# A change to a kernel

A Trainium2 kernel in raw Bass. Each change is traced through the code before it is run; then its result is given, and at the end why.

## The inputs

From the reference program:

~~~python
kernel_name = 'mk_conv_seq_d2_conv_nhwc64_f43b41'
~~~

The reference program's inputs, by name, type and shape:

~~~text
x: float32 [8, 64, 64, 64]
L0_conv_wf: float32 [64, 8]
L0_conv_bf: float32 [8]
L0_conv_wg: float32 [64, 8]
L0_conv_bg: float32 [8]
L0_conv_wh: float32 [64, 64]
L0_conv_bh: float32 [64]
L0_conv_gamma: float32 []
L1_conv_Wq: float32 [64, 64]
L1_conv_bq: float32 [64]
L1_conv_Wk: float32 [64, 64]
L1_conv_bk: float32 [64]
L1_conv_Wv: float32 [64, 64]
L1_conv_bv: float32 [64]
L1_conv_gamma: float32 [1]
~~~

## The kernel

This version passes the check below. Parts that the changes do not touch are left out, as marked.

~~~python
from contextlib import ExitStack
import concourse.bass as bass
from concourse import mybir
F32 = mybir.dt.float32
F16 = mybir.dt.float16
BF16 = mybir.dt.bfloat16
I32 = mybir.dt.int32
ALU = mybir.AluOpType
ACT = mybir.ActivationFunctionType
AX_X = mybir.AxisListType.X
ds = bass.ds
P = 128
BANK = 512
EXPONENT_BITS = 0x7F800000
HALF_TOP = 14
def attention_pair_kernel(nc, x, wf, bf, wg, bg, wh, bh, gamma0, wq, bq, wk, bk, wv, bv, gamma1, out):
    B, H, W, C = x.shape
    N = H * W
    CK = wf.shape[1]
    T = N // P
    C1 = C + 1
    NQ = N // BANK
    CH = 2 * BANK
    NCH = N // CH
    BPC = CH // P
    KS = 4 * CK
    KM = KS + 2
    HIGH = 2 * KS
    KX = HIGH + KS + 1
    UP = 12
    MAX_UP = 15
    GFW = 2 * CK
    PW = GFW + C
    TR = BANK // P
    RND = T // TR
    RT = T // BPC
    ATN = N // BANK
    ATS = T * ATN
    U0 = 8
    U1 = 2 * NCH
    LAG0 = 4
    LAG1 = 7
    STEPS0, STEPS1 = NCH * T, T * NCH
    FREE_ST, FREE_A, FREE_E0, FREE_S1, FREE_E1 = 2, 4, U0, 2, U1
    FREE = 1
    EARLY = U0 // 4
    LAST = T - U0
    MROW_AT = LAST + 2
    TURN_AT = 7
    DELAY = 1
    SUMS = 4
    SQ = CH // SUMS
    GROUP = 4
    ADDS = T // GROUP * (GROUP - 1) - 1
    TILES = BPC * ATN
# ... lines 56 to 59 left out
    with ExitStack() as ctx:
        def sb(name, shape, dt):
            return ctx.enter_context(nc.sbuf_tensor(name, shape, dt))
        def sem(name):
            return ctx.enter_context(nc.semaphore(name))
        score_banks = ctx.enter_context(nc.psum_tensor("score_banks", [P, 4, BANK], F32))
        sum_banks = ctx.enter_context(nc.psum_tensor("sum_banks", [P, 4, BANK], F32))
# ... lines 67 to 107 left out
        e_whole = sb("e_whole", [P, U1, CH], F32)
        o_tr = sb("o_tr", [P, NCH, BANK], F32)
        q_split = sb("q_split", [P, N], F16)
        k_high = sb("k_high", [P, N], F16)
        k_low = sb("k_low", [P, N], F16)
        v1 = sb("v1", [P, T, C], F32)
        v_scaled = sb("v_scaled", [P, 2, NCH, C], F32)
        no_bias = sb("no_bias", [P, 1], F32)
        bound = sb("bound", [P, 1], F32)
        pow2 = sb("pow2", [P, 1], F32)
        inv_pow2 = sb("inv_pow2", [P, 1], F32)
        up = sb("up", [P, 1], F32)
        down1 = sb("down1", [P, 1], F32)
        down = sb("down", [P, 1], F32)
        neg_down = sb("neg_down", [P, 1], F32)
        chunk_max = sb("chunk_max", [P, 2, NCH], F32)
        exp_bias = sb("exp_bias", [P, U1], F32)
        row_max1 = sb("row_max1", [P, 2], F32)
        below_max = sb("below_max", [P, 2, NCH], F32)
        chunk_w = sb("chunk_w", [P, 2, NCH], F32)
        part_sum = sb("part_sum", [P, 2, NCH], F32)
        part_scr = sb("part_scr", [P, NCH], F32)
        row_sum1 = sb("row_sum1", [P, 2], F32)
        inv_sum1 = sb("inv_sum1", [P, 2], F32)
        norm_w = sb("norm_w", [P, 2, NCH], F32)
        w_in, x_loaded, y_stored = sem("w_in"), sem("x_loaded"), sem("y_stored")
        ident_zero, stack_zero, ident_f, ident_ready, const_ready = sem("ident_zero"), sem("stack_zero"), sem("ident_f"), sem("ident_ready"), sem("const_ready")
        w_ready = sem("w_ready")
        xt_ps, xt_act, xt_dve = ([sem(f"{n}_{layer}") for layer in range(2)] for n in ("xt_ps", "xt_act", "xt_dve"))
        pj_ps, pj_act, pj_dve = sem("pj_ps"), sem("pj_act"), sem("pj_dve")
        high_ready, low_ready, g_stacked, f_stacked = sem("high_ready"), sem("low_ready"), sem("g_stacked"), sem("f_stacked")
# ... lines 139 to 141 left out
        a_ready, a_used = sem("a_ready"), sem("a_used")
        max_split, mrow_ps, mrow_sb = sem("max_split"), sem("mrow_ps"), sem("mrow_sb")
        st_ready, exp0_done, pv0_done = sem("st_ready"), sem("exp0_done"), sem("pv0_done")
        att0_ready, x_mid_ready = sem("att0_ready"), sem("x_mid_ready")
        bound_sent, bound_ps, w1s_ready = sem("bound_sent"), sem("bound_ps"), sem("w1s_ready")
        v1_ps, v1_sb = sem("v1_ps"), sem("v1_sb")
        qk_ps, high_done, low_done = sem("qk_ps"), sem("high_done"), sem("low_done")
        k_copied = [sem(f"k_copied_{j}") for j in range(NCH)]
        s_ready, bias_ready, exp1_done, pv1_done = sem("s_ready"), sem("bias_ready"), sem("exp1_done"), sem("pv1_done")
        below_ready, chunk_w_ready, y_ready = sem("below_ready"), sem("chunk_w_ready"), sem("y_ready")
        dve_step = sem("dve_step")
        h_weighted, v0_full, v0_copied, d0_copied, turned0 = sem("h_weighted"), sem("v0_full"), sem("v0_copied"), sem("d0_copied"), sem("turned0")
        e_added = sem("e_added")
        v_scaled_ready = sem("v_scaled_ready")
        o_act, o_dve, o_ps = sem("o_act"), sem("o_dve"), sem("o_ps")
        block = ctx.enter_context(nc.Block())
        N_W = 14
        def wait_x_tr(eng, image, layer, r=RT - 1):
            eng.wait_ge(xt_act[layer], image * RT + r + 1)
            eng.wait_ge(xt_dve[layer], image * RT + r + 1)
        def loads(image, early=False):
            return image + 1 if early else image * 2
        g_cols = g_tr[:, :, :].rearrange("k a n -> k (a n)")
        def on_pool(i):
            return i % GROUP != GROUP - 1
        def adds_with(i):
            return max((GROUP - 1) * (i // GROUP) + i % GROUP, 1)
        def half_of_blocks(r, odd):
            return x_tr[0:C, r * CH:(r + 1) * CH].rearrange("c (k a n) -> c k a n", a=2, n=P)[:, :, odd, :]
        def half_of_chunk(slot, odd):
            return e_whole[:, slot, :].rearrange("p (k a n) -> p k a n", a=2, n=P)[:, :, odd, :]
        @block.sync
        def _(sp):
            def load(image, first_block):
                sp.dma_start(x_in[:, first_block:first_block + T, :], x_t[image]).then_inc(x_loaded, 16)
            for col, w_, b_ in ((0, wg, bg), (CK, wf, bf), (GFW, wh, bh)):
                n = w_.shape[1]
                sp.dma_start(w0[0:C, col:col + n], w_).then_inc(w_in, 16)
                sp.dma_start(w0[C:C1, col:col + n], b_.unsqueeze(0)).then_inc(w_in, 16)
            load(0, 0)
            for k, w_, b_ in ((0, wq, bq), (1, wk, bk)):
                sp.dma_start(w1[0:C, k, :], w_).then_inc(w_in, 16)
                sp.dma_start(w1[C:C1, k, :], b_.unsqueeze(0)).then_inc(w_in, 16)
            sp.dma_start(w1v[0:C, :], wv).then_inc(w_in, 16)
            sp.dma_start(w1v[C:C1, :], bv.unsqueeze(0)).then_inc(w_in, 16)
            sp.dma_start(gammas[:, 0:1], gamma0.partition_broadcast(P)).then_inc(w_in, 16)
            sp.dma_start(gammas[:, 1:2], gamma1.partition_broadcast(P)).then_inc(w_in, 16)
# ... lines 189 to 192 left out
            with sp.Fori(0, B) as image:
# ... lines 194 to 198 left out
                for j in range(NCH):
                    cols = slice(j * CH, (j + 1) * CH)
                    for part, done in ((k_high, high_done), (k_low, low_done)):
                        sp.wait_ge(done, 2 * (image * NQ + (j + 1) * (CH // BANK)))
                        sp.dma_start(part[0:C, cols], part[C:P, cols]).then_inc(k_copied[j], 16)
                for j in range(NCH):
                    sp.wait_ge(y_ready, image * NCH + j + 1 + FREE)
                    sp.dma_start(out_t[image, :, j * BPC:(j + 1) * BPC, :],
                                 x_mid[:, j * BPC:(j + 1) * BPC, :]).then_inc(y_stored, 16)
# ... lines 208 to 236 left out
            def stack_g(image):
                pool.wait_ge(fg_abs_ready, image + 1)
                pool.sem_inc(pool_go, 1)
                nc.gpsimd.partition_all_reduce(fg_top[:, :], fg_abs[:, :], P,
                                               bass.bass_isa.ReduceOp.max).then_inc(fg_top_ready, 1)
                for half, (part, ready) in enumerate(((fg_high, high_ready), (fg_low, low_ready))):
                    pool.wait_ge(ready, image + 1)
                    src = part[:, :, 0, :].unsqueeze(2).to_broadcast([P, T, 2, CK])
                    one = ones_h[:, :].unsqueeze(2).unsqueeze(3).to_broadcast([P, T, 2, CK])
                    for col in (0, HIGH):
                        dst = g_stack[:, :, col:col + KS].rearrange("p t (r a c) -> p t r a c", r=2, a=2)[:, :, :, half, :]
                        nc.gpsimd.tensor_tensor(dst, src, one, ALU.mult).then_inc(g_stacked, 1)
            def add_probs(image, q, i):
                step = image * NCH * T + q * T + i
                acc = e_sum[:, q % 2, :]
                if i == 0:
                    return
                pool.wait_ge(exp0_done, step + 1 + FREE_ST)
                if i == 1:
                    pool.wait_ge(pv0_done, (image * NCH + max(q - 1, 0)) * T + FREE_E0)
                    nc.gpsimd.tensor_tensor(acc, e_whole[:, 0, :], e_whole[:, 1, :], ALU.add).then_inc(e_added, 1)
                    return
                pool.wait_ge(e_added, (image * NCH + q) * ADDS + adds_with(i) - 1)
                nc.gpsimd.tensor_tensor(acc, acc, e_whole[:, i % U0, :], ALU.add).then_inc(e_added, 1)
            def residual(image, q):
                pool.wait_ge(x_loaded, 16 * (2 * image + 3))
                pool.wait_ge(y_stored, (image * NCH + FREE) * 16)
                pool.wait_ge(att0_ready, image * NCH + q + 1 + FREE)
                nc.gpsimd.tensor_tensor(x_mid[:, q * BPC:(q + 1) * BPC, :], att0[:, :, :],
                                        x_in[:, (q + 1) * BPC:(q + 2) * BPC, :], ALU.add).then_inc(x_mid_ready, 1)
# ... lines 267 to 279 left out
        def _(pe):
            def transposes(image, layer, src):
                for r in range(RT):
                    if layer == 1:
                        pe.wait_ge(x_mid_ready, image * NCH + r + 1 + FREE)
                        pe.wait_ge(pj_act if r % 2 == 0 else pj_dve, (image + 2) * (RND // 2) + (RND - 4 + r) // 2 + 1)
                    for k in range(BPC // 2):
                        t = r * BPC + 2 * k
                        mm = nc.tensor.transpose(score_banks[:, r, k * P:(k + 1) * P],
                                                 src[:, t:t + 2, :].rearrange("p a c -> p (a c)"), ident[:, :])
                    mm.then_inc(xt_ps[layer], 1)
# ... lines 291 to 303 left out
            def transpose_stacks(image, rounds=range(NCH)):
                for r in rounds:
                    for src, stacked, used, ready, which in ((f_stack, f_stacked, ft_sb, ft_ps, 0),
                                                             (g_stack, g_stacked, gt_sb, gt_ps, 1)):
                        if r == 0:
                            pe.wait_ge(stacked, (image + 1) * 4)
                        if r >= 2:
                            pe.wait_ge(used, image * NCH + r - 1)
                        bank = sum_banks[:, 2 * (r % 2) + which, :].bitcast(F16)
                        for k in range(BPC):
                            mm = nc.tensor.transpose(bank[:, k * P:(k + 1) * P], src[:, r * BPC + k, :], ident_h[:, :])
                        mm.then_inc(ready, 1)
            def max_pass_tiles(ahead, blk, js, banks=2):
                image, par, q = ahead
                for j in js:
                    pe.wait_ge(a_used, image * ATS + q * TILES + blk * ATN + j + 1 + FREE_A - banks)
                    nc.tensor.matmul(sum_banks[:, (2 + j % banks) % 4, :],
                                     g_tr[HIGH:KX, par, q * CH + blk * P:q * CH + (blk + 1) * P],
                                     f_tr[HIGH:KX, par, j * BANK:(j + 1) * BANK], start=True, stop=True).then_inc(a_ready, 1)
            def max_rows(image, q):
                step = image * NCH * T + q * T + MROW_AT
                pe.wait_ge(max_split, image * NCH + q + 1)
                pe.wait_ge(exp0_done, step - 1 + 1 + FREE_ST)
                half = 2 * ((MROW_AT + 1) % 2)
                for k in range(BPC):
                    mm = nc.tensor.matmul(score_banks[0:KM, half + k // 4, (k % 4) * P:(k % 4 + 1) * P],
                                          c_stack[:, (q + 1) % 2, k, :], ident_h[:, :], start=True, stop=True)
                mm.then_inc(mrow_ps, 1)
            def first_max_rows():
                pe.wait_ge(a_used, TILES + EARLY * ATN + FREE_A)
                pe.wait_ge(max_split, 1)
                for k in range(BPC):
                    mm = nc.tensor.matmul(score_banks[0:KM, k // 4, (k % 4) * P:(k % 4 + 1) * P],
                                          c_stack[:, 0, k, :], ident_h[:, :], start=True, stop=True)
                mm.then_inc(mrow_ps, 1)
            def scores0(image, par, q, i, ahead=None, blk=None, js=()):
                pe.wait_ge(exp0_done, image * NCH * T + q * T + i + 1)
                for h in range(2):
                    mm = nc.tensor.matmul(score_banks[:, 2 * (i % 2) + h, :], f_tr[0:KM, par, i * P:(i + 1) * P],
                                          g_tr[0:KM, par, q * CH + h * BANK:q * CH + (h + 1) * BANK],
                                          start=True, stop=True)
                    if h == 1:
                        mm.then_inc(st_ready, 1)
                    if js:
                        max_pass_tiles(ahead, blk, js[h:h + 1])
            def open_sums(banks):
                for j in range(banks):
                    nc.tensor.matmul(sum_banks[:, j, :], zeros[:, :],
                                     zeros[:, :].unsqueeze(1).to_broadcast([P, BANK // P, P]), start=True, stop=True,
                                     skip_group_check=True)
            def values0(image, par, q, i):
                pe.wait_ge(exp0_done, image * NCH * T + q * T + i + 1 + FREE_ST)
                if i == 0:
                    pe.wait_ge(v0_copied, image * NCH + q + FREE)
                for half in range(2):
                    mm = nc.tensor.matmul(sum_banks[half * C:(half + 1) * C, 0, :], proj[:, par, i, GFW:PW],
                                          e_whole[:, i % U0, half * BANK:(half + 1) * BANK], start=i == 0, stop=i == T - 1,
                                          skip_group_check=True)
                if i == T - 1:
                    mm.then_inc(v0_full, 1)
                    return
                if on_pool(i):
                    mm.then_inc(pv0_done, 1)
                    return
                if i == GROUP - 1:
                    pe.wait_ge(d0_copied, image * NCH + q + FREE)
                sum_of(e_whole[:, i % U0, :], i == GROUP - 1, False).then_inc(pv0_done, 1)
            def last_sums0(image, q):
                sum_of(e_whole[:, (T - 1) % U0, :], False, False)
                pe.wait_ge(e_added, (image * NCH + q + 1) * ADDS)
                sum_of(e_sum[:, q % 2, :], False, True).then_inc(pv0_done, 1)
            def sum_of(terms, first, final):
                for c in range(SUMS):
                    rows = slice(c * (P // SUMS), (c + 1) * (P // SUMS))
                    mm = nc.tensor.matmul(sum_banks[rows, 1, 0:SQ], ones_w[:, :], terms[:, c * SQ:(c + 1) * SQ],
                                          start=first, stop=final, skip_group_check=True)
                return mm
            def turn0(image, q, step):
                pe.wait_ge(exp0_done, step - 1 + 1 + FREE_ST)
                pe.wait_ge(v0_copied, image * NCH + q + 1 + FREE)
                for k in range(BANK // P):
                    nc.tensor.transpose(score_banks[:, 0, k * P:(k + 1) * P], v_sb[:, k * P:(k + 1) * P], ident[:, :])
                pe.wait_ge(d0_copied, image * NCH + q + 1 + FREE)
                for k in range(SQ // P):
                    mm = nc.tensor.transpose(score_banks[:, 1, k * P:(k + 1) * P], d_sb[:, k * P:(k + 1) * P], ident[:, :])
                mm.then_inc(turned0, 1)
            def after(image, par, q):
                return (image, par, q) if q < NCH else (image + 1, 1 - par, q - NCH)
            def chunk0(image, par, q):
                if q == 0:
                    pe.wait_ge(exp1_done, image * STEPS1 + FREE_S1)
                pe.wait_ge(mrow_sb, image * NCH + q + 1)
                for i in range(T):
                    tiles = range(2 * (i % 4), 2 * (i % 4) + 2)
                    if q == 0 and i == 0:
                        pe.wait_ge(y_ready, image * NCH + FREE)
                    if q > 0 and i == TURN_AT + 1:
                        pe.wait_ge(att0_ready, image * NCH + q + FREE)
                    if i == MROW_AT + 1:
                        pe.wait_ge(mrow_sb, image * NCH + q + 2)
                    if i < LAST:
                        scores0(image, par, q, i, after(image, par, q + 1), EARLY + i // 4, tiles)
                    else:
                        scores0(image, par, q, i, after(image, par, q + 2), (i - LAST) // 4, tiles)
                    if i == MROW_AT:
                        max_rows(image, q)
                    if q == 0 or i > TURN_AT:
                        if i >= LAG0:
                            values0(image, par, q, i - LAG0)
                    elif i < LAG0:
                        values0(image, par, q - 1, T - LAG0 + i)
                    elif i == LAG0:
                        last_sums0(image, q - 1)
                    else:
                        values0(image, par, q, i - LAG0 - DELAY)
                        if i == TURN_AT:
                            turn0(image, q - 1, image * NCH * T + q * T + i)
                            values0(image, par, q, i - LAG0)
            def scores1(image, i, k, u):
                pe.wait_ge(exp1_done, image * STEPS1 + k + 1)
                for h in range(2):
                    col = (u % NCH) * CH + h * BANK
                    bank = score_banks[:, 2 * (u % 2) + h, :]
                    nc.tensor.matmul(bank, q_split[:, ds(i * P, P)], k_high[:, col:col + BANK], start=True, stop=False)
                    mm = nc.tensor.matmul(bank, q_split[:, ds(i * P, P)], k_low[:, col:col + BANK],
                                          start=False, stop=True)
                mm.then_inc(s_ready, 1)
            def values1(image, t, u):
                t, u = t + u // U1, u % U1
                i, j = t * 2 + u // NCH, u % NCH
                if j == 0:
                    pe.wait_ge(v_scaled_ready, image * T + i + 1)
                pe.wait_ge(exp1_done, image * STEPS1 + t * U1 + u + 1 + FREE_S1)
                for half in range(2):
                    mm = nc.tensor.matmul(sum_banks[half * C:(half + 1) * C, j, :].rearrange("c (k n) -> c k n", n=P),
                                          v_scaled[:, u // NCH, j, :], half_of_chunk(u, half),
                                          start=False, stop=True, skip_group_check=True)
                mm.then_inc(pv1_done, 1)
            def turn_back(image):
                for j in range(NCH):
                    pe.wait_ge(o_act if j % 2 == 0 else o_dve, image * (NCH // 2) + j // 2 + 1)
                    for k in range(BANK // P):
                        mm = nc.tensor.transpose(sum_banks[:, j, k * P:(k + 1) * P], o_tr[:, j, k * P:(k + 1) * P],
                                                 ident[:, :])
                    mm.then_inc(o_ps, 1)
            pe.wait_ge(ident_ready, 1)
            pe.wait_ge(const_ready, 10)
# ... lines 451 to 463 left out
            def image_steps(image, par):
# ... lines 465 to 470 left out
                pe.wait_ge(att0_ready, (image + 1) * NCH + FREE)
                pe.wait_ge(exp0_done, (image + 1) * NCH * T + FREE_ST)
                project0(image + 2, par, False)
                transposes(image, 1, x_mid)
                for r in range(NCH):
                    wait_x_tr(pe, image, 1, r)
                    for k in range(BPC):
                        t = r * BPC + k
                        mm = nc.tensor.matmul(score_banks[:, r, k * C:(k + 1) * C], x_tr[:, t * P:(t + 1) * P],
                                              w1v[:, :], start=True, stop=True)
                    mm.then_inc(v1_ps, 1)
                    if r == NCH - 2:
                        pe.wait_ge(bound_sent, image + 1)
                        nc.tensor.matmul(sum_banks[:, 0, 0:1], bound_in[:, :].to_broadcast([C1, P]), ones[:, :],
                                         start=True, stop=True).then_inc(bound_ps, 1)
                pe.wait_ge(w1s_ready, image + 1)
                pe.wait_ge(mrow_sb, (image + 1) * NCH + 1)
                pe.wait_ge(att0_ready, (image + 1) * NCH + FREE)
                pe.wait_ge(a_used, ((image + 1) * NCH + 1) * TILES + EARLY * ATN + FREE_A)
                for c in range(NQ):
                    if c < 4:
# ... lines 492 to 494 left out
                    nc.tensor.matmul(score_banks[:, c % 4, :], w1s[:, :], x_tr[:, c * BANK:(c + 1) * BANK],
                                     start=True, stop=True).then_inc(qk_ps, 1)
                def steps1(t, first):
                    for u in range(U1):
                        if first and u < 2:
                            pe.wait_ge(low_done, 2 * ((image + 1) * NQ - 2 + 2 * u))
                        if first and u < NCH:
                            pe.wait_ge(k_copied[u], 32 * (image + 1))
                        scores1(image, t * 2 + u // NCH, t * U1 + u, u)
                        if first and 0 < u <= NCH:
                            transpose_stacks(image + 2, [u - 1])
                        if first and u == LAG1:
                            pe.wait_ge(ft_sb, (image + 3) * NCH)
                            pe.wait_ge(gt_sb, (image + 3) * NCH)
                            open_sums(NCH)
                        if not first or u >= LAG1:
                            values1(image, t, u - LAG1)
                steps1(0, True)
                with pe.Fori(1, T // 2) as t:
                    steps1(t, False)
                for u in range(U1 - LAG1, U1):
                    values1(image, T // 2 - 1, u)
                turn_back(image)
            with pe.Fori(0, B // 2) as two:
                for par in range(2):
                    image_steps(two * 2 + par, par)
        @block.scalar
        def _(act):
            def transposed(image, layer):
                for r in range(RT):
                    act.wait_ge(xt_ps[layer], image * RT + r + 1)
                    nc.scalar.copy(half_of_blocks(r, 0), score_banks[0:C, r, :].rearrange("c (k n) -> c k n", n=P)
                                   ).then_inc(xt_act[layer], 1)
            def max_rows(chunk, place, bank):
                act.wait_ge(mrow_ps, chunk + 1)
                nc.scalar.copy(g_cols[KS:KM, place * CH:(place + 1) * CH].rearrange("p (a n) -> p a n", a=2),
                               score_banks[KS:KM, bank:bank + 2, :]).then_inc(mrow_sb, 1)
            def copy_values0(image, q):
                act.wait_ge(v0_full, image * NCH + q + 1)
                nc.scalar.copy(v_sb[:, :], sum_banks[:, 0, :]).then_inc(v0_copied, 1)
            def chunk0(image, par, q):
                for i in range(T):
                    step = image * NCH * T + q * T + i
                    if i == MROW_AT:
                        max_rows(image * NCH + q + 1, (par * NCH + q + 1) % (2 * NCH), 2 * ((i + 1) % 2))
                    act.wait_ge(st_ready, step + 1)
                    act.wait_ge(pv0_done, step + 1)
                    if on_pool(i) and i >= U0:
                        act.wait_ge(e_added, (image * NCH + q) * ADDS + adds_with(i - U0))
                    elif on_pool(i) and q > 0:
                        act.wait_ge(e_added, (image * NCH + q - 1) * ADDS + adds_with(T + i - U0))
                    nc.scalar.activation(e_whole[:, i % U0, :].rearrange("p (a n) -> p a n", a=2),
                                         score_banks[:, 2 * (i % 2):2 * (i % 2) + 2, :],
                                         ACT.Exp, bias=no_bias[:, 0:1], scale=down0[:, par:par + 1]
                                         ).then_inc(exp0_done, 1)
                    if q > 0 and i == LAG0 - 1:
                        copy_values0(image, q - 1)
            def project0(image, par):
                transposed(image, 0)
                for r in range(0, RND, 2):
                    act.wait_ge(pj_ps, image * RND + r + 1)
                    nc.scalar.copy(proj[:, par, r * TR:(r + 1) * TR, 0:PW],
                                   score_banks[:, r % 4, :].rearrange("p (k n) -> p k n", k=TR)[:, :, 0:PW]
                                   ).then_inc(pj_act, 1)
            def stack_f(image):
                for half, (part, ready) in enumerate(((fg_high, high_ready), (fg_low, low_ready))):
                    act.wait_ge(ready, image + 1)
                    src = part[:, :, 1, :].unsqueeze(2).to_broadcast([P, T, 2, CK])
                    for col in (2 * CK * half, HIGH + 2 * CK * half):
                        dst = f_stack[:, :, col:col + 2 * CK].rearrange("p t (r c) -> p t r c", r=2)
                        nc.scalar.copy(dst, src).then_inc(f_stacked, 1)
            def transposed_f(image, par, rounds=range(NCH)):
                for r in rounds:
                    act.wait_ge(ft_ps, image * NCH + r + 1)
                    nc.scalar.copy(f_tr[:, par, r * CH:(r + 1) * CH],
                                   sum_banks[:, 2 * (r % 2), :].bitcast(F16)).then_inc(ft_sb, 1)
            act.wait_ge(const_ready, 10)
            for image in range(2):
                project0(image, image)
# ... lines 574 to 576 left out
            def image_steps(image, par):
# ... lines 578 to 582 left out
                for r in range(NCH):
                    act.wait_ge(v1_ps, image * NCH + r + 1)
                    nc.scalar.copy(v1[:, r * BPC:(r + 1) * BPC, :],
                                   score_banks[:, r, :].rearrange("p (k c) -> p k c", k=BPC)).then_inc(v1_sb, 1)
                    if r == NCH - 2:
                        stack_f(image + 2)
                for c in range(NQ):
                    act.wait_ge(qk_ps, image * NQ + c + 1)
                    for dst, rows in ((q_split, slice(0, C)), (k_high, slice(C, P))):
                        nc.scalar.copy(dst[rows, c * BANK:(c + 1) * BANK], score_banks[rows, c % 4, :]
                                       ).then_inc(high_done, 1)
                def steps1(t, first):
                    for u in range(U1):
                        step = image * STEPS1 + t * U1 + u
                        act.wait_ge(bias_ready, step + 1)
                        act.wait_ge(pv1_done, step + 1)
                        nc.scalar.activation(e_whole[:, u, :].rearrange("p (a n) -> p a n", a=2),
                                             score_banks[:, 2 * (u % 2):2 * (u % 2) + 2, :],
                                             ACT.Exp, bias=exp_bias[:, u:u + 1], scale=down[:, 0:1],
                                             accum_out=part_sum[:, u // NCH, u % NCH:u % NCH + 1]
                                             ).then_inc(exp1_done, 1)
                        if u % NCH == NCH - 1:
                            odd = u // NCH
                            act.wait_ge(below_ready, image * T + t * 2 + odd + 1)
                            nc.scalar.activation(chunk_w[:, odd, :], below_max[:, odd, :], ACT.Exp
                                                 ).then_inc(chunk_w_ready, 1)
                        if first and 0 < u <= NCH:
                            transposed_f(image + 2, par, [u - 1])
                steps1(0, True)
                with act.Fori(1, T // 2) as t:
                    steps1(t, False)
                act.wait_ge(pv1_done, (image + 1) * STEPS1 + FREE_E1)
                for j in range(0, NCH, 2):
                    nc.scalar.copy(o_tr[:, j, :], sum_banks[:, j, :]).then_inc(o_act, 1)
            with act.Fori(0, B // 2) as two:
                for par in range(2):
                    image_steps(two * 2 + par, par)
        @block.vector
        def _(dve):
            class Chain:
                base, n = 0, 0
                def count(self, ins):
                    ins.then_inc(dve_step, 1)
                    self.n += 1
                def link(self, ins):
                    self.count(ins)
                    self.wait()
                def wait(self):
                    dve.wait_ge(dve_step, self.base + self.n)
            chain = Chain()
            nc.vector.memset(x_tr[C:C1, :], 1.0).then_inc(const_ready, 1)
            nc.vector.memset(x_abs[C:C1, :], 1.0).then_inc(const_ready, 1)
            dve.wait_ge(w_in, 16 * N_W)
            chain.link(nc.vector.tensor_reduce(w_row[:, :], w1[:, :, :], mybir.AxisListType.XY, ALU.add,
                                               apply_absolute_value=True))
            nc.vector.tensor_scalar(w0[:, GFW:PW], w0[:, GFW:PW], gammas[0:C1, 0:1], None, ALU.mult).then_inc(h_weighted, 1)
            START = chain.n
            LINK_PIECES, LINK_MAX, LINK_ATT = 6, 2, 1
            LINK_BOUND, LINK_CHUNK, LINK_BELOW, LINK_W = 8, 1, 1, 3
            LINK_BLOCK = NCH * LINK_CHUNK + LINK_BELOW + LINK_W
            L0 = NCH * (LINK_MAX + LINK_ATT)
            BETWEEN = LINK_PIECES + LINK_BOUND
            PER_IMAGE = L0 + BETWEEN + T * LINK_BLOCK
            def transposed(image, layer):
                for r in range(RT):
                    dve.wait_ge(xt_ps[layer], image * RT + r + 1)
                    nc.vector.tensor_copy(half_of_blocks(r, 1), score_banks[C:P, r, :]
                                          .rearrange("c (k n) -> c k n", n=P)).then_inc(xt_dve[layer], 1)
            def block_max(chunk, blk, js, banks=2):
                for j in js:
                    dve.wait_ge(a_ready, chunk * TILES + blk * ATN + j + 1)
                    nc.vector.reduce_max(tile_max[:, blk, j:j + 1], sum_banks[:, (2 + j % banks) % 4, :], AX_X
                                         ).then_inc(a_used, 1)
            def copy_sums0(image, q):
                dve.wait_ge(pv0_done, (image * NCH + q + 1) * T + FREE_E0)
                nc.vector.tensor_copy(d_sb[:, :], sum_banks[:, 1, 0:SQ]).then_inc(d0_copied, 1)
            def chunk0(image, par, q):
                ahead = image * NCH + q + 1
                for i in range(T):
                    tiles = range(2 * (i % 4), 2 * (i % 4) + 2)
                    if i < LAST:
                        block_max(ahead, EARLY + i // 4, tiles)
                    else:
                        block_max(ahead + 1, (i - LAST) // 4, tiles)
                    if q > 0 and i == LAG0:
                        copy_sums0(image, q - 1)
                    if q > 0 and i == TURN_AT:
                        attention0(image, q - 1)
                    if i == LAST - 1:
                        split_max(ahead, (par * NCH + q + 1) % (2 * NCH))
            def split_max(chunk, place):
                dve.wait_ge(a_used, (chunk + 1) * TILES + FREE_A)
                c_high, c_low = c_stack[:, place % 2, :, KS], c_stack[:, place % 2, :, KS + 1]
                chain.link(nc.vector.reduce_max(row_max0[:, :], tile_max[:, :, :], AX_X))
                chain.link(nc.vector.tensor_scalar(c_high, row_max0[:, :], -2.0 ** -MAX_UP, None, ALU.mult))
                nc.vector.scalar_tensor_tensor(c_low, row_max0[:, :], -2.0 ** -MAX_UP, c_high,
                                               ALU.mult, ALU.subtract).then_inc(max_split, 1)
            def attention0(image, q):
                dve.wait_ge(turned0, image * NCH + q + 1)
                dve.wait_ge(x_mid_ready, image * NCH + q + FREE)
                sums = score_banks[:, 1, 0:SQ].rearrange("p (k c r) -> p c k r", k=SQ // P, c=SUMS)[:, :, :, 0]
                values = score_banks[:, 0, :].rearrange("p (k a c) -> p a k c", a=2, c=C)
                chain.link(nc.vector.reciprocal(inv_sum0[:, :].rearrange("p (c k) -> p c k", c=SUMS), sums))
                nc.vector.tensor_tensor(att0[:, :, :].rearrange("p (a k) c -> p a k c", a=2), values,
                                        inv_sum0[:, :].rearrange("p (a k) -> p a k", a=2).unsqueeze(3)
                                        .to_broadcast([P, 2, BPC // 2, C]), ALU.mult).then_inc(att0_ready, 1)
            def rebase(value):
                chain.base, chain.n = value, 0
            def project0(image, par):
                transposed(image, 0)
                for r in range(1, RND, 2):
                    dve.wait_ge(pj_ps, image * RND + r + 1)
                    nc.vector.tensor_copy(proj[:, par, r * TR:(r + 1) * TR, 0:PW],
                                          score_banks[:, r % 4, :].rearrange("p (k n) -> p k n", k=TR)[:, :, 0:PW]
                                          ).then_inc(pj_dve, 1)
# ... lines 698 to 716 left out
            def transposed_g(image, par, rounds=range(NCH)):
                for r in rounds:
                    dve.wait_ge(gt_ps, image * NCH + r + 1)
                    nc.vector.tensor_copy(g_tr[:, par, r * CH:(r + 1) * CH],
                                          sum_banks[:, 2 * (r % 2) + 1, :].bitcast(F16)).then_inc(gt_sb, 1)
            dve.wait_ge(const_ready, 10)
            for image in range(2):
                rebase(image * LINK_PIECES + START)
# ... lines 725 to 735 left out
            def image_steps(image, par):
# ... lines 737 to 745 left out
                transposed(image, 1)
                wait_x_tr(dve, image, 1)
                chain.link(nc.vector.tensor_reduce(x_abs[0:C, :], x_tr[0:C, :], AX_X, ALU.max, apply_absolute_value=True))
                nc.vector.tensor_tensor(bound_in[:, :], x_abs[:, :], w_row[:, :], ALU.mult).then_inc(bound_sent, 1)
                pieces(image + 2, par)
                dve.wait_ge(bound_ps, image + 1)
                chain.link(nc.vector.tensor_scalar(bound[:, :], sum_banks[:, 0, 0:1], 2.0 ** -100, None, ALU.max))
                chain.link(nc.vector.tensor_scalar(pow2[:, :].bitcast(I32), bound[:, :].bitcast(I32), EXPONENT_BITS,
# ... lines 754 to 759 left out
                nc.vector.tensor_scalar(w1s[:, :], w1[:, :, :].rearrange("p a c -> p (a c)"), up[0:C1, 0:1], None,
                                        ALU.mult).then_inc(w1s_ready, 1)
                for c in range(NQ):
                    dve.wait_ge(high_done, 2 * (image * NQ + c + 1))
                    cols = slice(c * BANK, (c + 1) * BANK)
                    nc.vector.tensor_tensor(q_split[C:P, cols], score_banks[0:C, c % 4, :], q_split[0:C, cols],
                                            ALU.subtract).then_inc(low_done, 1)
                    nc.vector.tensor_tensor(k_low[C:P, cols], score_banks[C:P, c % 4, :], k_high[C:P, cols],
                                            ALU.subtract).then_inc(low_done, 1)
                assert chain.n == BETWEEN
                def weigh_chunks(i, par):
                    dve.wait_ge(chunk_w_ready, image * T + i + 1)
                    dve.wait_ge(exp1_done, image * STEPS1 + (i + 1) * NCH + FREE_S1)
                    chain.link(nc.vector.tensor_tensor_reduce(
                        out=part_scr[:, :], in0=part_sum[:, par, :], in1=chunk_w[:, par, :], scale=1.0, scalar=0.0,
                        op0=ALU.mult, op1=ALU.add, accum_out=row_sum1[:, par:par + 1]))
                    chain.link(nc.vector.reciprocal(inv_sum1[:, par:par + 1], row_sum1[:, par:par + 1]))
                    chain.count(nc.vector.tensor_scalar(norm_w[:, par, :], chunk_w[:, par, :], inv_sum1[:, par:par + 1],
                                                       None, ALU.mult))
                def weigh_values(i, par):
                    dve.wait_ge(pv1_done, image * NCH * T + i * NCH + FREE_E1 - NCH)
                    nc.vector.tensor_tensor(v_scaled[:, par, :, :],
                                            v1[:, i, :].unsqueeze(1).to_broadcast([P, NCH, C]),
                                            norm_w[:, par, :].unsqueeze(2).to_broadcast([P, NCH, C]), ALU.mult
                                            ).then_inc(v_scaled_ready, 1)
                def steps1(t, first):
                    for u in range(U1):
                        k = image * NCH * T + t * U1 + u
                        odd, j = u // NCH, u % NCH
                        dve.wait_ge(s_ready, k + 1)
                        chain.link(nc.vector.reduce_max(chunk_max[:, odd, j:j + 1],
                                                        score_banks[:, 2 * (u % 2):2 * (u % 2) + 2, :]
                                                        .rearrange("p a n -> p (a n)"), AX_X))
                        nc.vector.tensor_scalar(exp_bias[:, u:u + 1], chunk_max[:, odd, j:j + 1], neg_down[:, 0:1],
                                                None, ALU.mult).then_inc(bias_ready, 1)
                        if j == NCH - 1:
                            chain.link(nc.vector.reduce_max(row_max1[:, odd:odd + 1], chunk_max[:, odd, :], AX_X))
                            nc.vector.tensor_scalar(below_max[:, odd, :], chunk_max[:, odd, :],
                                                    row_max1[:, odd:odd + 1], down[:, 0:1], ALU.subtract, ALU.mult
                                                    ).then_inc(below_ready, 1)
                        if first and 0 < u <= NCH:
                            transposed_g(image + 2, par, [u - 1])
                        if not (first and odd == 0):
                            if j == 0:
                                weigh_chunks(t * 2 + odd - 1, 1 - odd)
                            elif j == 1:
                                weigh_values(t * 2 + odd - 1, 1 - odd)
                main = start + L0 + BETWEEN
                rebase(main)
                steps1(0, True)
                with dve.Fori(1, T // 2) as t:
                    rebase(main + t * (2 * LINK_BLOCK) - LINK_W)
                    steps1(t, False)
                    assert chain.n == 2 * LINK_BLOCK
                rebase(start + PER_IMAGE - LINK_W)
                weigh_chunks(T - 1, 1)
                chain.wait()
                weigh_values(T - 1, 1)
                dve.wait_ge(pv1_done, (image + 1) * STEPS1 + FREE_E1)
                for j in range(1, NCH, 2):
                    nc.vector.tensor_copy(o_tr[:, j, :], sum_banks[:, j, :]).then_inc(o_dve, 1)
                for j in range(NCH):
                    dve.wait_ge(o_ps, image * NCH + j + 1)
                    blocks = slice(j * BPC, (j + 1) * BPC)
                    nc.vector.scalar_tensor_tensor(
                        out=x_mid[:, blocks, :].rearrange("p k c -> p (k c)"), in0=sum_banks[:, j, :],
                        scalar=gammas[:, 1:2], in1=x_mid[:, blocks, :].rearrange("p k c -> p (k c)"),
                        op0=ALU.mult, op1=ALU.add).then_inc(y_ready, 1)
            with dve.Fori(0, B // 2) as two:
                for par in range(2):
                    image_steps(two * 2 + par, par)
_INS = ['x', 'L0_conv_wf', 'L0_conv_bf', 'L0_conv_wg', 'L0_conv_bg', 'L0_conv_wh', 'L0_conv_bh', 'L0_conv_gamma',
        'L1_conv_Wq', 'L1_conv_bq', 'L1_conv_Wk', 'L1_conv_bk', 'L1_conv_Wv', 'L1_conv_bv', 'L1_conv_gamma']
def kernel(**inputs):
# ... lines 834 to 839 left out
    for name in _INS:
        a = _np.ascontiguousarray(inputs[name])
        arrays[f"in_{name}_dram"] = a
        args.append(nc.dram_tensor(f"in_{name}_dram", a.shape, _mybir.dt.from_np(a.dtype), kind="ExternalInput").ap())
    shape = tuple(inputs['x'].shape)
    args.append(nc.dram_tensor("out_0_dram", shape, _mybir.dt.float32, kind="ExternalOutput").ap())
# ... lines 846 to 849 left out
~~~

## The check

Each version is built for the chip and then run in the instruction-level simulator with its race detector on. The run must end, and the outputs must be finite and agree with the reference within bounds. A version can fail by a data race, a semaphore race, a deadlock, NaN or inf, wrong values, a read of memory that it has not written, or a refusal by the build. The simulator fills memory that was never written with NaN and refuses most reads of bytes that still belong to an earlier tile.

## Change 1, to the kernel above

~~~diff
--- before.py
+++ after.py
@@ -41,7 +41,7 @@
     LAG0 = 4
     LAG1 = 7
     STEPS0, STEPS1 = NCH * T, T * NCH
-    FREE_ST, FREE_A, FREE_E0, FREE_S1, FREE_E1 = 2, 4, U0, 2, U1
+    FREE_ST, FREE_A, FREE_E0, FREE_S1, FREE_E1 = 2, 4, U0, 4, U1
     FREE = 1
     EARLY = U0 // 4
     LAST = T - U0
@@ -120,13 +120,12 @@
         down1 = sb("down1", [P, 1], F32)
         down = sb("down", [P, 1], F32)
         neg_down = sb("neg_down", [P, 1], F32)
-        chunk_max = sb("chunk_max", [P, 2, NCH], F32)
         exp_bias = sb("exp_bias", [P, U1], F32)
-        row_max1 = sb("row_max1", [P, 2], F32)
-        below_max = sb("below_max", [P, 2, NCH], F32)
+        scaled_scr = sb("scaled_scr", [P, CH], BF16)
+        neg_row1 = sb("neg_row1", [P, 2], F32)
         chunk_w = sb("chunk_w", [P, 2, NCH], F32)
-        part_sum = sb("part_sum", [P, 2, NCH], F32)
-        part_scr = sb("part_scr", [P, NCH], F32)
+        part_sum = sb("part_sum", [P, 2, NCH, 2], F32)
+        part_scr = sb("part_scr", [P, NCH, 2], F32)
         row_sum1 = sb("row_sum1", [P, 2], F32)
         inv_sum1 = sb("inv_sum1", [P, 2], F32)
         norm_w = sb("norm_w", [P, 2, NCH], F32)
@@ -148,7 +147,7 @@
         qk_ps, high_done, low_done = sem("qk_ps"), sem("high_done"), sem("low_done")
         k_copied = [sem(f"k_copied_{j}") for j in range(NCH)]
         s_ready, bias_ready, exp1_done, pv1_done = sem("s_ready"), sem("bias_ready"), sem("exp1_done"), sem("pv1_done")
-        below_ready, chunk_w_ready, y_ready = sem("below_ready"), sem("chunk_w_ready"), sem("y_ready")
+        row_ready, chunk_w_ready, y_ready = sem("row_ready"), sem("chunk_w_ready"), sem("y_ready")
         dve_step = sem("dve_step")
         h_weighted, v0_full, v0_copied, d0_copied, turned0 = sem("h_weighted"), sem("v0_full"), sem("v0_copied"), sem("d0_copied"), sem("turned0")
         e_added = sem("e_added")
@@ -391,7 +390,7 @@
                 return (image, par, q) if q < NCH else (image + 1, 1 - par, q - NCH)
             def chunk0(image, par, q):
                 if q == 0:
-                    pe.wait_ge(exp1_done, image * STEPS1 + FREE_S1)
+                    pe.wait_ge(exp1_done, 2 * image * STEPS1 + FREE_S1)
                 pe.wait_ge(mrow_sb, image * NCH + q + 1)
                 for i in range(T):
                     tiles = range(2 * (i % 4), 2 * (i % 4) + 2)
@@ -420,20 +419,22 @@
                             turn0(image, q - 1, image * NCH * T + q * T + i)
                             values0(image, par, q, i - LAG0)
             def scores1(image, i, k, u):
-                pe.wait_ge(exp1_done, image * STEPS1 + k + 1)
                 for h in range(2):
+                    pe.wait_ge(exp1_done, 2 * (image * STEPS1 + k) + h + 1)
                     col = (u % NCH) * CH + h * BANK
                     bank = score_banks[:, 2 * (u % 2) + h, :]
-                    nc.tensor.matmul(bank, q_split[:, ds(i * P, P)], k_high[:, col:col + BANK], start=True, stop=False)
-                    mm = nc.tensor.matmul(bank, q_split[:, ds(i * P, P)], k_low[:, col:col + BANK],
-                                          start=False, stop=True)
+                    for k_part in (k_high, k_low):
+                        for c in range(2):
+                            mm = nc.tensor.matmul(bank[c * C:(c + 1) * C, :], q_split[:, i * P + c * C:i * P + (c + 1) * C],
+                                                  k_part[:, col:col + BANK], start=k_part is k_high, stop=k_part is k_low,
+                                                  skip_group_check=True)
                 mm.then_inc(s_ready, 1)
             def values1(image, t, u):
                 t, u = t + u // U1, u % U1
                 i, j = t * 2 + u // NCH, u % NCH
                 if j == 0:
                     pe.wait_ge(v_scaled_ready, image * T + i + 1)
-                pe.wait_ge(exp1_done, image * STEPS1 + t * U1 + u + 1 + FREE_S1)
+                pe.wait_ge(exp1_done, 2 * (image * STEPS1 + t * U1 + u + 1) + FREE_S1)
                 for half in range(2):
                     mm = nc.tensor.matmul(sum_banks[half * C:(half + 1) * C, j, :].rearrange("c (k n) -> c k n", n=P),
                                           v_scaled[:, u // NCH, j, :], half_of_chunk(u, half),
@@ -509,9 +510,8 @@
                             open_sums(NCH)
                         if not first or u >= LAG1:
                             values1(image, t, u - LAG1)
-                steps1(0, True)
-                with pe.Fori(1, T // 2) as t:
-                    steps1(t, False)
+                for t in range(T // 2):
+                    steps1(t, t == 0)
                 for u in range(U1 - LAG1, U1):
                     values1(image, T // 2 - 1, u)
                 turn_back(image)
@@ -596,16 +596,16 @@
                         step = image * STEPS1 + t * U1 + u
                         act.wait_ge(bias_ready, step + 1)
                         act.wait_ge(pv1_done, step + 1)
-                        nc.scalar.activation(e_whole[:, u, :].rearrange("p (a n) -> p a n", a=2),
-                                             score_banks[:, 2 * (u % 2):2 * (u % 2) + 2, :],
-                                             ACT.Exp, bias=exp_bias[:, u:u + 1], scale=down[:, 0:1],
-                                             accum_out=part_sum[:, u // NCH, u % NCH:u % NCH + 1]
-                                             ).then_inc(exp1_done, 1)
+                        for h in range(2):
+                            nc.scalar.activation(e_whole[:, u, h * BANK:(h + 1) * BANK], score_banks[:, 2 * (u % 2) + h, :],
+                                                 ACT.Exp, bias=exp_bias[:, u:u + 1], scale=down[:, 0:1],
+                                                 accum_out=part_sum[:, u // NCH, u % NCH, h:h + 1]
+                                                 ).then_inc(exp1_done, 1)
                         if u % NCH == NCH - 1:
                             odd = u // NCH
-                            act.wait_ge(below_ready, image * T + t * 2 + odd + 1)
-                            nc.scalar.activation(chunk_w[:, odd, :], below_max[:, odd, :], ACT.Exp
-                                                 ).then_inc(chunk_w_ready, 1)
+                            act.wait_ge(row_ready, image * T + t * 2 + odd + 1)
+                            nc.scalar.activation(chunk_w[:, odd, :], exp_bias[:, odd * NCH:(odd + 1) * NCH], ACT.Exp,
+                                                 scale=-1.0, bias=neg_row1[:, odd:odd + 1]).then_inc(chunk_w_ready, 1)
                         if first and 0 < u <= NCH:
                             transposed_f(image + 2, par, [u - 1])
                 steps1(0, True)
@@ -638,8 +638,8 @@
             nc.vector.tensor_scalar(w0[:, GFW:PW], w0[:, GFW:PW], gammas[0:C1, 0:1], None, ALU.mult).then_inc(h_weighted, 1)
             START = chain.n
             LINK_PIECES, LINK_MAX, LINK_ATT = 6, 2, 1
-            LINK_BOUND, LINK_CHUNK, LINK_BELOW, LINK_W = 8, 1, 1, 3
-            LINK_BLOCK = NCH * LINK_CHUNK + LINK_BELOW + LINK_W
+            LINK_BOUND, LINK_W = 8, 3
+            LINK_BLOCK = LINK_W
             L0 = NCH * (LINK_MAX + LINK_ATT)
             BETWEEN = LINK_PIECES + LINK_BOUND
             PER_IMAGE = L0 + BETWEEN + T * LINK_BLOCK
@@ -769,14 +769,16 @@
                 assert chain.n == BETWEEN
                 def weigh_chunks(i, par):
                     dve.wait_ge(chunk_w_ready, image * T + i + 1)
-                    dve.wait_ge(exp1_done, image * STEPS1 + (i + 1) * NCH + FREE_S1)
+                    dve.wait_ge(exp1_done, 2 * (image * STEPS1 + (i + 1) * NCH) + FREE_S1)
                     chain.link(nc.vector.tensor_tensor_reduce(
-                        out=part_scr[:, :], in0=part_sum[:, par, :], in1=chunk_w[:, par, :], scale=1.0, scalar=0.0,
+                        out=part_scr[:, :, :], in0=part_sum[:, par, :, :],
+                        in1=chunk_w[:, par, :].unsqueeze(2).to_broadcast([P, NCH, 2]), scale=1.0, scalar=0.0,
                         op0=ALU.mult, op1=ALU.add, accum_out=row_sum1[:, par:par + 1]))
                     chain.link(nc.vector.reciprocal(inv_sum1[:, par:par + 1], row_sum1[:, par:par + 1]))
                     chain.count(nc.vector.tensor_scalar(norm_w[:, par, :], chunk_w[:, par, :], inv_sum1[:, par:par + 1],
                                                        None, ALU.mult))
                 def weigh_values(i, par):
+                    chain.wait()
                     dve.wait_ge(pv1_done, image * NCH * T + i * NCH + FREE_E1 - NCH)
                     nc.vector.tensor_tensor(v_scaled[:, par, :, :],
                                             v1[:, i, :].unsqueeze(1).to_broadcast([P, NCH, C]),
@@ -787,16 +789,13 @@
                         k = image * NCH * T + t * U1 + u
                         odd, j = u // NCH, u % NCH
                         dve.wait_ge(s_ready, k + 1)
-                        chain.link(nc.vector.reduce_max(chunk_max[:, odd, j:j + 1],
-                                                        score_banks[:, 2 * (u % 2):2 * (u % 2) + 2, :]
-                                                        .rearrange("p a n -> p (a n)"), AX_X))
-                        nc.vector.tensor_scalar(exp_bias[:, u:u + 1], chunk_max[:, odd, j:j + 1], neg_down[:, 0:1],
-                                                None, ALU.mult).then_inc(bias_ready, 1)
+                        nc.vector.tensor_scalar(scaled_scr[:, :], score_banks[:, 2 * (u % 2):2 * (u % 2) + 2, :]
+                                                .rearrange("p a n -> p (a n)"), neg_down[:, 0:1], None, ALU.mult, ALU.min,
+                                                accum_out=exp_bias[:, u:u + 1]).then_inc(bias_ready, 1)
                         if j == NCH - 1:
-                            chain.link(nc.vector.reduce_max(row_max1[:, odd:odd + 1], chunk_max[:, odd, :], AX_X))
-                            nc.vector.tensor_scalar(below_max[:, odd, :], chunk_max[:, odd, :],
-                                                    row_max1[:, odd:odd + 1], down[:, 0:1], ALU.subtract, ALU.mult
-                                                    ).then_inc(below_ready, 1)
+                            dve.wait_ge(bias_ready, k + 1)
+                            nc.vector.tensor_reduce(neg_row1[:, odd:odd + 1], exp_bias[:, odd * NCH:(odd + 1) * NCH],
+                                                    AX_X, ALU.min).then_inc(row_ready, 1)
                         if first and 0 < u <= NCH:
                             transposed_g(image + 2, par, [u - 1])
                         if not (first and odd == 0):
@@ -813,7 +812,6 @@
                     assert chain.n == 2 * LINK_BLOCK
                 rebase(start + PER_IMAGE - LINK_W)
                 weigh_chunks(T - 1, 1)
-                chain.wait()
                 weigh_values(T - 1, 1)
                 dve.wait_ge(pv1_done, (image + 1) * STEPS1 + FREE_E1)
                 for j in range(1, NCH, 2):
~~~

### Trace

**Step 1. The diff, hunk by hunk.**
- `FREE_S1` goes from 2 to 4. It is the credit on `exp1_done`.
- `chunk_max`, `row_max1` and `below_max` go. `scaled_scr` [P, CH] BF16 and `neg_row1` [P, 2] arrive. `part_sum` and `part_scr` gain a last axis of 2.
- `below_ready` becomes `row_ready`.
- PE `chunk0` waits for `2 * image * STEPS1 + FREE_S1`.
- PE `scores1` waits per half and issues eight matmuls of 64 output rows on `score_banks`.
- PE `values1` waits on doubled counts. The PE `Fori` over `t` is unrolled.
- ACT issues two exps per step, and `chunk_w` now reads `exp_bias` and `neg_row1`.
- The `LINK_*` constants shrink to 3 per block.
- `weigh_chunks` and `weigh_values` get a new count, a broadcast operand and `chain.wait()`.
- DVE `steps1` has one `tensor_scalar` with an accumulator per step and a min reduction per block. The tail loses its `chain.wait()`.

**Step 2. Bank reuse in `scores1`.** Step k half h writes bank `2 * (u % 2) + h`, last read at step k-2 half h. Each exp adds 1, so with credit 4 that exp brings `exp1_done` to 4 + 2(k-2) + h + 1 = 2k + h + 1. The wait is `2 * (image * STEPS1 + k) + h + 1`, the same number. For k=0, h=0 it asks 1 and for k=1, h=1 it asks 4, both met by credit. For k=2, h=0 it asks 5, the first exp. Does DVE still read that bank? ACT passed `bias_ready, step + 1` before exp, so the DVE read is complete. While PE fills half 0, ACT may read half 1, which is another bank. The credit itself is given in a left-out line, presumably through `FREE_S1`.

**Step 3. The other `exp1_done` waits.** `values1` asks 2(step+1)+4, both halves of its step. With u=7 and LAG1=7 it takes step 0 and asks 6. With u=0 at t=1, `u - LAG1` is -7, so t becomes 0 and u becomes 1: correct. `weigh_chunks` for i=0 asks 2*NCH+4, all exps of the block. `chunk0` at q=0 asks for every exp of the previous images. No printed wait keeps the old scale.

**Step 4. Split matmuls.** `bank[c * C:(c + 1) * C, :]` starts at partition 0 or 64 when C is 64, and the stationary slice has 64 columns, so the rows land as before. The order is high c0, high c1, low c0, low c1. Does the second `start=True` erase the first half's bits? The Trainium skill's PSUM page limits the clearing to the bank times the quadrants written; 0-1 and 2-3 are disjoint. `stop` falls on `k_low`. The increment sits on the last matmul, and matmuls complete in program order. K is 128 for all, so no two row tiles meet in a bank.

**Step 5. Unrolling PE.** `i` is now a Python integer, as the plain slice needs. The range t=0..T//2-1 equals the old first trip plus the loop, and only t=0 is `first`. The final eight-step drain of `values1` is untouched.

**Step 6. ACT exps.** Each half writes 512 elements of `e_whole[:, u, :]` and its own `part_sum` element. Slot reuse is still guarded by `pv1_done, step + 1` with credit 8. `part_sum` of block 0 is rewritten at step 8, after `bias_ready` 9. DVE issues that increment after the step-4 `weigh_chunks`, whose reduction is linked. Block 1 is read at step 8 and rewritten at step 12 in the same way.

**Step 7. The new maximum.** `neg_down * s` reduced by min gives minus down times the chunk maximum, if `op1` acts as the accumulator's reduction; the Trainium skill does not say how the builder spells this. Were the accumulator seeded with 0, or the value rounded, `chunk_w` would use the same `exp_bias` as the exps, so the normalisation would still cancel. The output is BF16 in SBUF and the input fp32 in PSUM, with one tensor from PSUM: legal. The accumulator destination is fp32.

**Step 8. `chunk_w`.** It computes exp(-exp_bias + neg_row1) = exp(down*(chunk max - row max)), the old value. `neg_row1` reads the last `exp_bias` on the same engine; `dve.wait_ge(bias_ready, k + 1)` covers that, including k=3. ACT waits for `row_ready`. Is `exp_bias[:, 0:4]` overwritten at step 8 too early? DVE passed `chunk_w_ready` and `exp1_done` in `weigh_chunks` at step 4. Slots 4..7 are written at steps 12..15, after the waits at step 8. `neg_row1` follows the same waits.

**Step 9. Consecutive writes to `scaled_scr`.** Steps k and k+1 both write it, and `s_ready` for k+1 implies only `bias_ready` of k-1. Nobody reads it. If the next op is held, VectorE is strict FIFO and the next op starts only when the pipe empties, so the writes are ordered; the warning there concerns reads after writes. A stricter detector would be the risk.

**Step 10. Chain counts.** First trip: one `weigh_chunks`, n=3. Trip t=1 has base main+6-3 = main+3, matching. Each loop trip has two calls, n=6 = `2 * LINK_BLOCK`. The last base is main+3T-3, equal to the end of trip T/2-1. The assert holds.

**Step 11. Waits that left with `chain.link`.** `norm_w` is only counted, then read by `weigh_values`; the new `chain.wait()` opens that function and serves the tail. The link after `reduce_max` also covered earlier DVE writes such as `neg_down`. Its writing lines are left out. If it was linked, all is well; the `high_done` waits depend on `w1s_ready`, issued by DVE between them, so much completed work separates them. `down` feeds ACT through `bias_ready`, again later than its write.

**Step 12. Reduction shape and space.** `part_sum[:, par, :, :]` is [P, NCH, 2], and `chunk_w` is broadcast to the same; the sum over both axes is the row sum. `scaled_scr` adds 2 KiB per partition; the total cannot be formed from printed lines.

**Step 13. Weighing.** No printed line gives a failure. The riskiest new accesses are the accumulator write of `exp_bias`, closed by `dve.wait_ge(bias_ready, k + 1)` and `bias_ready` on ACT, and the unread `scaled_scr` overwrites, closed by engine order. The remaining doubts are the builder's accumulator form and the hidden `neg_down` line. The forecast is a pass.

Verdict before the run: it passes the check (chance of passing: 77 in 100).

### Result

The version failed with a data race.

~~~text
RaceCondition: Single-core race (core 0)
WRITE(scaled_scr) without proper synchronization with prior op WRITE(scaled_scr) which is DVE instruction #457, but this WRITE is only synchronized with DVE instructions through #456.
Prior Instruction I-17488 : DVE TensorScalarPtr wait:S[s_ready]>=R[DVE_tmp_17485] out=[dt.bfloat16@scaled_scr_set:[[1024, 128], [1, 1024]], dt.float32@exp_bias_set:[[8, 128], [1, 1]]] in=[dt.float32@score_banks_set:[[2048, 128], [1, 1024]], dt.float32@neg_down_set:[[1, 128], [1, 1]]] op0=AluOpType.mult reverse0=False op1=AluOpType.min reverse1=False apply_transpose=False is_tensor_scalar_addr=False is_scalar_tensor_tensor=False is_tensor_tensor_scan=False negate_second_output=False  update:S[bias_ready]++1
Current Instruction I-17492 : DVE TensorScalarPtr wait:S[s_ready]>=R[DVE_tmp_17489] out=[dt.bfloat16@scaled_scr_set:[[1024, 128], [1, 1024]], dt.float32@exp_bias_set+1:[[8, 128], [1, 1]]] in=[dt.float32@score_banks_set+1024:[[2048, 128], [1, 1024]], dt.float32@neg_down_set:[[1, 128], [1, 1]]] op0=AluOpType.mult reverse0=False op1=AluOpType.min reverse1=False apply_transpose=False is_tensor_scalar_addr=False is_scalar_tensor_tensor=False is_tensor_tensor_scan=False negate_second_output=False  update:S[bias_ready]++1
~~~

## Trying a fix

Step 9 named these unread overwrites but accepted engine order. The current write, step 1's `tensor_scalar`, is synchronized only through DVE #456; step 0's write of `scaled_scr` is #457. Here `s_ready` gives no completion of #457. Each step must first wait for the previous `bias_ready`, count `k`.

~~~diff
--- before.py
+++ after.py
@@ -790,4 +790,5 @@
                         odd, j = u // NCH, u % NCH
                         dve.wait_ge(s_ready, k + 1)
+                        dve.wait_ge(bias_ready, k)
                         nc.vector.tensor_scalar(scaled_scr[:, :], score_banks[:, 2 * (u % 2):2 * (u % 2) + 2, :]
                                                 .rearrange("p a n -> p (a n)"), neg_down[:, 0:1], None, ALU.mult, ALU.min,
~~~

Steps 0 to k-1 add exactly k to `bias_ready`, so the wait orders every overwrite, across trips and images too, and asks 0 at the start. Its producers are all earlier on DVE, so it adds no cycle, and no chain count or space changes. What remains is a fault that the first race hid: the accumulator's value, a later wait in weighing, or a credit in a left-out line. The printed counts argue for a pass. Chance of passing: 84 in 100.

The patched version passed the check.

The pass confirms that ordering each `scaled_scr` write after the previous one closes the reported race and that no further fault shows in the check; the patched version was not run on a chip. The patch cures the pair with a real wait and keeps the whole change. As nothing reads `scaled_scr`, the wait changes no result through this pair; it supplies the order that the checker asks for. The try said that each step must wait, but after a step with `j == NCH - 1` the existing `dve.wait_ge(bias_ready, k + 1)` already orders the next write, so there the new wait is redundant. Waiting for `k + 1` right after each `tensor_scalar` would serve too.

## Why change 1 failed

The deciding rule comes from the message: to this checker a DVE write must be synchronised with the previous DVE write of the same bytes, and queue order does not count.

In the original kernel `chain.link(nc.vector.reduce_max(...))` waited in every step, and no step wrote a shared scratch; the discarded output `part_scr` in `weigh_chunks` was linked as well.

On a chip the failing version does no harm through this pair: nothing reads the scratch, and the `exp_bias` columns differ. The Trainium skill also makes VectorE a strict FIFO, though an unheld next op starts before the pipe empties. Not run on a chip.

The trace in hindsight. Step 9 went wrong. It named the right pair and found that `s_ready` for step k+1 "implies only `bias_ready` of k-1". It then closed with "VectorE is strict FIFO and the next op starts only when the pipe empties, so the writes are ordered", assuming without a check that the race detector accepts engine order. Step 13 repeated this as "closed by engine order".

The printed code spoke against it: the kernel waits on its own engine's counts through `chain.link`, and this change adds `dve.wait_ge(bias_ready, k + 1)` for a DVE read of DVE's own write. In the first trip the failing version has no such wait between u=0 and u=1; the patched version has one.

Step 7 was loose as well: a minimum seeded with 0 would cancel in the normalisation only while no exp underflows, which it did not check. Step 5 miscounted the drain: `for u in range(U1 - LAG1, U1)` with `U1` 8 and `LAG1` 7 runs seven steps, not eight, which has no bearing on the fault. The counts of steps 2, 3, 6 and 10 hold on a recount.

To carry over. When a change removes a per-step self-wait on VectorE and adds a discarded output, find which semaphore orders each write of that scratch after the previous one, even if nobody reads it. If the waits reach back only two steps, one buffer is a race to this checker, while a wait on the previous write's own count closes it.
